# A change to a kernel

A Trainium2 kernel in raw Bass. Each change is traced through the code before it is run; then its result is given, and at the end why.

## The inputs

From the reference program:

~~~python
kernel_name = 'mk_gps_d1_gnn_r8_dc9ed9'
~~~

The reference program's inputs, by name, type and shape:

~~~text
x: float32 [6250, 256]
src: int32 [100000]
dst: int32 [100000]
L0_gnn_W: float32 [256, 256]
L0_gnn_b: float32 [256]
L0_mix_wq: float32 [256, 256]
L0_mix_bq: float32 [256]
L0_mix_wk: float32 [256, 256]
L0_mix_bk: float32 [256]
L0_mix_wv: float32 [256, 256]
L0_mix_bv: float32 [256]
L0_mix_wo: float32 [256, 256]
L0_mix_bo: float32 [256]
L0_ffn_gate_w: float32 [256, 8]
L0_ffn_gate_b: float32 [8]
L0_ffn_w1: float32 [8, 256, 1024]
L0_ffn_b1: float32 [8, 1024]
L0_ffn_w2: float32 [8, 1024, 256]
L0_ffn_b2: float32 [8, 256]
~~~

## The kernel

This version passes the check below. Parts that the changes do not touch are left out, as marked.

~~~python
from contextlib import ExitStack
import concourse.bass as bass
from concourse import mybir
F32 = mybir.dt.float32
F16 = mybir.dt.float16
I32 = mybir.dt.int32
ALU = mybir.AluOpType
ACT = mybir.ActivationFunctionType
AX = mybir.AxisListType.X
P = 128
D = 256
DK = D // P
DX = D + 1
HEADS = 8
HD = D // HEADS
HB = P // HD
N = 6250
NT = -(-N // P)
# ... lines 19 to 21 left out
G = 4
RQ = 7
FIRST = 4
RING = RQ * G
TRIPS = 2
BODY = TRIPS * RQ
IDX = BODY * G
HALF = IDX // 2
EQ = -(-EC // (G * BODY)) * BODY
TURNS = EQ // BODY
ECP = EQ * G
# ... lines 33 to 39 left out
NX = 8
F = 1024
FC = F // P
CAP = 977
SLOTS = 1024
JOBS = SLOTS // P
LO = 2048.0
ROW = D + 4
# ... lines 48 to 54 stand in the diff
BEHIND = 2
T0 = 10
LEAD = 3
END = NT + BEHIND
J0 = END - T0
PLANNED = J0 + LEAD
JB = 4
# ... lines 62 to 68 left out
def gps_block(nc, x, src, dst, gnn_w, gnn_b, wq, bq, wk, bk, wv, bv, wo, bo,
# ... lines 70 to 76 left out
    with ExitStack() as ctx:
        def sb(name, shape, dt=F32):
            return ctx.enter_context(nc.sbuf_tensor(name, shape, dt))
# ... lines 80 to 87 left out
        def upper_of(n):
            upper[0] += n
            assert upper[0] <= NX * FC * D
# ... lines 91 to 106 left out
        shared = sb("shared", [P, FIRST * G * D + NT * DX])
        x0 = FIRST * G * D
        gathered = shared[:, 0:RING * D].bitcast(F16).rearrange("p (s d) -> p s d", d=2 * D)
        groups = gathered.rearrange("p (r g) d -> p r g d", g=G)
        dif = shared[:, 0:NB * D].rearrange("p (b d) -> p b d", d=D)
        xall = shared[:, x0:x0 + NT * DX].rearrange("p (t d) -> p t d", d=DX)
        at = [RING * D]
        def part_of(n):
            at[0] += n
            assert at[0] <= x0 + NT * DX, at[0] - x0 - NT * DX
# ... lines 117 to 120 left out
        jrow = part_of(JB * ROW).rearrange("p (a d) -> p a d", a=JB)
# ... lines 122 to 128 left out
        qr, qe, qf, qn = part_of(D), part_of(D), part_of(D), part_of(D)
# ... lines 130 to 133 left out
        gs = shared[:, set0:set0 + DK * DX].rearrange("p (k n) -> p k n", k=DK)
        gt = shared[:, set0 + 600:set0 + 600 + DK * D].rearrange("p (k n) -> p k n", k=DK)
        ksr = shared[:, set0 + 1200:set0 + 1200 + D]
        kvt = shared[:, set0 + 1500:set0 + 1500 + DK * P].rearrange("p (k n) -> p k n", k=DK)
        early0 = NB * D
        turned_w = shared[:, early0:early0 + 2 * DK * D].rearrange("p (w k n) -> p w k n", w=2, k=DK)
        wide_b = shared[:, early0 + 2 * DK * D:early0 + 2 * DK * D + 3 * DK * P].rearrange("p (w k n) -> p w k n", w=3, k=DK)
        bo_f = shared[:, early0 + 1800:early0 + 1800 + D]
# ... lines 142 to 148 stand in the diff
        gbias = sb("gbias", [P, 2, DK])
        gcon = sb("gcon", [P, 3, NX])
        xgs = sb("xgs", [P, NT, NX])
        std = sb("std", [P, NT])
        bqs = sb("bqs", [P, DK])
        gbs = sb("gbs", [P, NX])
        ident = sb("ident", [P, P])
# ... lines 156 to 162 left out
        eps = sb("eps", [P, 3])
        src_t = sb("src_t", [P, ECP], I32)
        dst_t = sb("dst_t", [P, ECP + (EARLY - 1) * G])
# ... lines 166 to 179 left out
        onehot = sb("onehot", [P, OQ, G, P], F16)
# ... lines 181 to 208 left out
        pQ = bank("pQ")
        pH0 = bank("pH0")
        pH1 = bank("pH1")
        pY = bank("pY")
        pX = bank("pX")
        names = """w_in w_late w_more w_big consts iota_ok ident_ok e_src e_dst e_padded e_f32 e_ps e_copied e_bound e_bt e_lohi
# ... lines 215 to 222 stand in the diff
        landed = [sem(f"landed{j}") for j in range(RQ)]
        x_in = [sem(f"x_in{i}") for i in range(BATCHES)]
        block = ctx.enter_context(nc.Block())
        class Chain:
            def __init__(self, eng, s, at=0):
                self.eng, self.s, self.n, self.at = eng, s, 0, at
# ... lines 229 to 232 left out
            def mark(self, ins):
                ins.then_inc(self.s, 1)
                self.n += 1
            def wait(self):
                self.eng.wait_ge(self.s, self.at + self.n)
        def hold(eng, name):
            eng.sem_inc(S[name], 1)
# ... lines 240 to 247 left out
        def keys_ps(t):
            return (pT, pQ, pX, pY)[t % KB][:, 0:GW]
# ... lines 250 to 259 left out
        def _(sp):
# ... lines 261 to 290 left out
            with nc.allow_non_contiguous_dma(reason="bias columns"):
# ... lines 292 to 297 left out
            for i in range(1, NX):
                sp.dma_start(rows_t[i * JOBS:(i + 1) * JOBS, :, :].rearrange("s p d -> p s d"),
                             empty.rearrange("p (a d) -> p a d", a=1).broadcast_to([P, JOBS, ROW])).then_inc(S["zeroed"], 16)
# ... lines 301 to 303 left out
            def load_res(t, last=False):
                sp.wait_ge(S["tb_ok"], t)
                hold(sp, "sp_hold")
# ... lines 307 to 310 left out
            def store_x1(t, last=False):
                sp.wait_ge(S["x1_ok"], t + 1)
                hold(sp, "sp_hold")
                if last:
                    sp.dma_start(out[(NT - 1) * P:N, :], rows_sb[0:LAST, t % RB, 0:D]).then_inc(S["row_st"], 16)
                else:
                    sp.dma_start(out_t[bass.ds(t, 1), :, :].rearrange("t p d -> p (t d)"),
                                 rows_sb[:, bass.ds(t % RB, 1), 0:D].rearrange("p a d -> p (a d)")).then_inc(S["row_st"], 16)
            def stored(t):
                sp.wait_ge(S["row_st"], t * 16 + 16)
                sp.sem_inc(S["row_stored"], 1)
            def load_rows(j, scattered, first=False):
                sp.wait_ge(S["plan_ok"], j + 1)
                hold(sp, "sp_hold")
# ... lines 325 to 331 stand in the diff
                    hold(sp, "sp_hold")
                sp.dma_start(jrow[:, bass.ds(j % JB, 1), :].rearrange("p a d -> p (a d)"),
                             rows_t[bass.ds(tile, 1), :, :].rearrange("t p d -> p (t d)")).then_inc(S["j_in"], 16)
            def load_weights(j, first=False):
                e = load_plan(sp, j, 1)
                for h, (used, name) in enumerate((("h0_ps", "w1a_in"), ("h1_ps", "w1b_in"))):
                    if not first:
                        sp.wait_ge(S[used], j)
                        hold(sp, "sp_hold")
                    sp.dma_start(w1b[:, h, :, :], w1_v[bass.ds(e * DK, DK), :, h * 512:h * 512 + 512].rearrange("k p f -> p k f")).then_inc(S[name], 16)
            def load_bias(j, first=False):
                e = load_plan(sp, j, 1)
                if not first:
                    sp.wait_ge(S["y_sb"], j)
                    hold(sp, "sp_hold")
                sp.dma_start(b2r, b2[bass.ds(e, 1), :].broadcast_to([P, D])).then_inc(S["b2_in"], 16)
            def step(t, rows=True, weights=True, bias=True):
                if not isinstance(t, int) or 1 <= t <= NT:
                    store_x1(t - 1, isinstance(t, int) and t == NT)
                if rows:
                    load_rows(t - T0 + 2, t * 16 - 16, rows == "first")
                if not isinstance(t, int) or t + 1 < NT:
                    load_res(t + 1, isinstance(t, int) and t + 1 == NT - 1)
                if weights:
                    load_weights(t - T0 + 1, weights == "first")
                if bias:
                    load_bias(t - T0, bias == "first")
                if not isinstance(t, int) or 1 <= t <= NT:
# ... lines 360 to 370 left out
            sp.wait_ge(S["tail_ok"], 1)
# ... lines 372 to 381 left out
            hold(sp, "sp_hold")
            sp.wait_ge(S["zeroed"], 16 * (NX - 1))
        @block.gpsimd
        def _(g):
# ... lines 386 to 390 left out
            g.memset(ident[:, :], 0.0).then_inc(S["consts"], 1)
# ... lines 392 to 394 left out
            g.memset(eps[:, 0:1], EPS).then_inc(S["consts"], 1)
            g.memset(eps[:, 1:2], 1e-6).then_inc(S["consts"], 1)
            g.memset(eps[:, 2:3], float(2 * P)).then_inc(S["consts"], 1)
            g.memset(xall[:, :, D:DX], 1.0).then_inc(S["consts"], 1)
# ... lines 399 to 402 left out
            g.affine_select(out=ident[:, :], in_=ident[:, :], compare_op=ALU.not_equal, fill=1.0, base=0,
# ... lines 404 to 407 left out
            g.dma_start(rows_t[0:JOBS, :, :].rearrange("s p d -> p s d"),
                        empty.rearrange("p (a d) -> p a d", a=1).broadcast_to([P, JOBS, ROW])).then_inc(S["scat_done"], 16)
            g.dma_start(rows_t[NX * JOBS, :, :], empty).then_inc(S["fin_sc"], 16)
            for i in range(BATCHES):
                g.wait_ge(S["ln_rs"], i + 1)
                for t in batch_tiles(i)[0:HALF_B]:
                    g.tensor_scalar(xall[:, t, 0:D], xall[:, t, 0:D], mv[:, t, 0:1], rstd[:, t:t + 1],
                                    ALU.subtract, ALU.mult).then_inc(S["ln_xn"], 1)
# ... lines 416 to 418 left out
                h = n // 2
                with g.If(t[0] < t[1] + h):
                    pick(t, h, f)
                with g.Else():
                    pick((t[0], t[1] + h), n - h, f)
                g.sem_inc(S["pool_hold"], 1)
# ... lines 425 to 431 stand in the diff
                                         fin[:, b, :], None,
                                         bounds_check=N - 1, oob_is_err=False).then_inc(S["fin_sc"], 16)
                pick((g.snap(j % FB), 0), FB, send)
            def event(t, done_r):
                g.wait_ge(S["scat_done"], t * 16 + 16)
                g.sem_inc(S["row_free"], 1)
                g.wait_ge(S["row_ok"], t + 1)
                hold(g, "pool_hold")
                def send(b):
                    g.indirect_dma_start(rows[:, :], bass.IndirectOffsetOnAxis(ap=row_at[:, b:b + 1], axis=0), rows_sb[:, b, :], None,
                                         bounds_check=NX * SLOTS - 1, oob_is_err=False).then_inc(S["scat_done"], 16)
                pick((g.snap(t % RB), 0), RB, send)
                with g.If(T0 - 1 < t):
                    finish(g.snap(done_r))
                    g.reg_add(done_r, done_r, 1)
                    g.sem_inc(S["pool_hold"], 1)
            def load_end(reg, t):
# ... lines 449 to 451 left out
                g.reg_add(reg, reg, -1)
            def events(tile, tend, done_r, f):
                with g.While(lambda: g.snap(tend) < f - LAG):
                    event(g.snap(tile), done_r)
                    g.reg_add(tile, tile, 1)
# ... lines 457 to 464 left out
            def gather(i, q, tile=None, tend=None, done_r=None):
                s = q % RQ
                first = isinstance(i, int) and i == 0
                f = i * BODY + q
                if q % 2 == 0 and not (first and q < RQ):
                    events(tile, tend, done_r, f)
                if q % RQ == 0:
                    g.wait_ge(S["idx_ok"], i * 2 + q // RQ + 1)
                    hold(g, "pool_hold")
                g.wait_ge(S["slots"], f + 1)
                hold(g, "pool_hold")
                for j in range(G):
                    g.indirect_dma_start(gathered[:, s * G + j, :], None, table[:, :],
                                         bass.IndirectOffsetOnAxis(ap=idx[:, q * G + j:q * G + j + 1], axis=0)).then_inc(landed[s], 16)
                if not (first and q == 0):
                    report((s - 1) % RQ, (i * TRIPS + (q - 1) // RQ + 1) * 16 * G)
                if q % RQ == 0:
# ... lines 482 to 490 left out
            with g.register("tile_no") as tile, g.register("tile_end") as tend, g.register("jobs_done") as done_r:
# ... lines 492 to 499 left out
                report(RQ - 1, turns * TRIPS * 16 * G)
                with g.Fori(g.snap(tile), NT) as t:
                    event(t, done_r)
            g.wait_ge(S["tail_ok"], 1)
# ... lines 504 to 507 left out
        def _(a):
# ... lines 509 to 511 left out
            with nc.allow_non_contiguous_dma(reason="bias columns"):
# ... lines 513 to 517 left out
            def std_(i):
                t0, n = i * NB, len(batch_tiles(i))
                a.wait_ge(S["ln_stats"], i + 1)
                a.activation(std[:, t0:t0 + n], mv[:, t0:t0 + n, 1], ACT.Sqrt, bias=eps[:, 0:1]).then_inc(S["ln_std"], 1)
            def columns_out(t):
                a.wait_ge(S["xt_ps"], t + 1)
                a.activation(xts[:, t, :, :].rearrange("p k n -> p (k n)"), turned(t), ACT.Copy).then_inc(S["xt_sb"], 1)
            def high(t):
                normed(a, t)
                a.activation(tall[:, t, 0:D], xall[:, t, 0:D], ACT.Copy).then_inc(S["ln_hi"], 1)
            def low(t):
                a.wait_ge(S["ln_dif"], t + 1)
                a.activation(tall[:, t, D:2 * D], dif[:, t % NB, :], ACT.Copy, scale=LO).then_inc(S["ln_lo"], 1)
            std_(0)
            std_(1)
            for t in range(NT + 2):
# ... lines 534 to 541 left out
                if t == 3 * NB:
                    for w, b in enumerate((pH0, pH1)):
                        a.wait_ge(S["gw_wide"], w + 1)
                        a.activation(turned_w[:, w, :, :].rearrange("p k n -> p (k n)"), b[:, :], ACT.Copy).then_inc(S["gw_sb"], 1)
# ... lines 546 to 555 left out
            for k in range(DK):
                ins = a.activation(gs[:, k, :], (pH0, pH1)[k][:, 0:DX], ACT.Copy)
            ins.then_inc(S["gs_ok"], 1)
            a.wait_ge(S["gt_ps"], 1)
            a.activation(gt[:, :, :].rearrange("p k n -> p (k n)"), pY[:, :], ACT.Copy)
            a.activation(ksr[0:1, :], pX[0:1, 0:D], ACT.Copy).then_inc(S["gt_ok"], 1)
            a.wait_ge(S["m_ps"], 1)
            for k in range(DK):
                a.activation(ms[:, k, :], (pQ, pT)[k][:, 0:GW], ACT.Copy).then_inc(S["ms_ok"], 1)
# ... lines 565 to 567 left out
            def ready(t):
                a.wait_ge(S["rdeg_ok"], t + 1)
                a.sem_inc(S["act_hold"], 1)
                a.activation(ss, pA[:, 0:D], ACT.Copy, scale=rdeg[:, 0:1]).then_inc(S["ah_ok"], 1)
            def count_on(t):
                b = nodes_of(t)
                a.activation(b, b, ACT.Identity, bias=eps[:, 2:3]).then_inc(S["nodes_ok"], 1)
            def query(t, den=True):
                if isinstance(t, int) and t == 0:
                    a.wait_ge(S["qd_ps"], 1)
                else:
                    a.wait_ge(S["qf_ok"], t)
                    a.sem_inc(S["act_hold"], 1)
                    a.wait_ge(S["qd_ps"], t + 1)
                for out_, f in ((qr, ACT.Relu), (qe, ACT.Exp)):
                    for k in range(DK):
# ... lines 584 to 591 stand in the diff
            def softmax(t):
                a.wait_ge(S["nmx_ok"], t + 1)
                a.sem_inc(S["act_hold"], 1)
                a.activation(rows_sb[:, t % RB, C_RSTD:C_NMR + 1], rn[:, :], ACT.Copy)
                a.activation(lg[:, 1, :], lg[:, 0, :], ACT.Exp, bias=sc[:, 4:5], accum_out=sc[:, 5:6]).then_inc(S["ex_ok"], 1)
            def job_rows(j):
                a.wait_ge(S["j_in"], j * 16 + 16)
                a.sem_inc(S["act_hold"], 1)
                a.activation(xj, jrow[:, j % JB, 0:D], ACT.Identity,
                             scale=jrow[:, j % JB, C_RSTD:C_RSTD + 1],
                             bias=jrow[:, j % JB, C_NMR:C_NMR + 1]).then_inc(S["xj_ok"], 1)
            def job_bias(j):
                a.wait_ge(S["b2_in"], j * 16 + 16)
                a.sem_inc(S["act_hold"], 1)
                a.activation(b2r, b2r, ACT.Copy, scale=jrow[:, j % JB, C_PRB:C_PRB + 1]).then_inc(S["b2_ok"], 1)
            def columns(t, node, job):
                a.wait_ge(S["t_ps"], t + 1)
                lo, hi = 0 if node else D, 2 * D if job else D
                a.activation(cols[:, lo:hi], pT[:, lo:hi], ACT.Copy).then_inc(S["t_sb"], 1)
            def hidden(j):
                e = load_plan(a, j, 1)
                for h, (name, ph) in enumerate((("h0_ps", pH0), ("h1_ps", pH1))):
                    a.wait_ge(S[name], j + 1)
                    for c in range(FC // 2):
                        ins = a.activation(hs[:, h * FC // 2 + c, :], ph[:, c * P:(c + 1) * P], ACT.Relu,
                                           bias=b1s[:, bass.ds(e * FC + h * FC // 2 + c, 1)])
                    ins.then_inc(S["h_sb"], 1)
            def step(t, turn=True, work=True, out_=True):
                inner = not isinstance(t, int)
                if inner or t < NT:
                    ready(t)
                if inner or t + 2 < NT:
                    count_on(t)
                if inner or t + 1 < NT:
                    query(t + 1)
                if inner or t < NT:
# ... lines 628 to 630 left out
                if inner or 1 <= t <= NT:
# ... lines 632 to 634 left out
                columns(t, inner or t < NT, turn)
                if out_:
                    job_bias(t - T0 - 1)
                if inner or 1 <= t <= NT:
# ... lines 639 to 649 left out
            a.wait_ge(S["tail_ok"], 1)
# ... lines 651 to 661 left out
        def _(pe):
            pe.wait_ge(S["ident_ok"], 2)
            def turn_edges(a):
                pe.wait_ge(S["e_f32"], a + 1)
                for b in range(EBLK):
                    o = ((pT, pQ), (pX, pY))[a][b // 4][:, (b % 4) * P:(b % 4 + 1) * P]
                    ins = pe.transpose(o, edge_f(a)[:, b, :], ident[:, :])
                ins.then_inc(S["e_ps"], 1)
            def turn(t):
# ... lines 671 to 673 left out
                for k in range(DK):
                    ins = pe.transpose(turned(t)[:, k * P:(k + 1) * P], xall[:, t, k * P:(k + 1) * P], ident[:, :])
                ins.then_inc(S["xt_ps"], 1)
            turn_edges(0)
            for t in range(NT):
# ... lines 679 to 681 left out
                if t == 2 * NB:
                    pe.wait_ge(S["w_in"], 16 * 7)
                    for w, b in ((wgs, pH0), (wos, pH1)):
                        for k in range(DK):
                            for i in range(DK):
                                ins = pe.transpose(b[:, i * D + k * P:i * D + (k + 1) * P], w[:, k, i * P:(i + 1) * P], ident[:, :])
# ... lines 688 to 710 left out
            pe.matmul(pX[0:NT, 0:1], new_row[0:1, 0:NT], ident[0:1, 0:1], start=True, stop=True).then_inc(S["e_newps"], 1)
# ... lines 712 to 716 left out
            for k in range(DK):
                pe.matmul(gp[k][:, 0:DX], zero16, any16[:, 0:DX], start=True, stop=False)
# ... lines 719 to 726 left out
            def sum_keys(t, b, rows_n=P, last=False):
                pe.wait_ge(S["kk_ok"], t + 1)
                for k in range(DK):
                    ins = pe.matmul(gp[k][:, 0:DX], kr[0:rows_n, b, k * P:(k + 1) * P], xall[0:rows_n, t, :], start=False, stop=last)
# ... lines 731 to 733 left out
            with pe.register("held") as at_r, pe.register("pair") as pair_r, pe.register("now") as now_r, pe.register("lo") as lo_r, pe.register("mid") as mid_r, pe.register("last") as last_r:
# ... lines 735 to 739 left out
                def add(f, final, late=False):
                    n = pe.snap(f - pe.snap(lo_r))
                    pe.wait_ge(S["relayed"], f + 1)
                    pe.sem_inc(S["pe_hold"], 1)
                    if late:
                        pe.reg_add(pair_r, pair_r, 1)
                        pe.wait_ge(S["oh_late"], pe.snap(pair_r))
                    for j in range(G):
                        stop = final and j == G - 1
                        m = pe.matmul(pA[:, :], onehot[:, n % OQ, j, :], groups[:, f % RQ, j, :], start=False, stop=stop)
                        if j == G - 1 and not final:
# ... lines 751 to 755 left out
                def sum_start(w, t):
# ... lines 757 to 762 left out
                    with pe.If(at_ < lo):
# ... lines 764 to 766 left out
                        pe.sem_inc(S["pe_hold"], 1)
# ... lines 768 to 770 left out
                    pe.sem_inc(S["pe_hold"], 1)
                def sum_some():
                    now, mid, last = pe.snap(now_r), pe.snap(mid_r), pe.snap(last_r)
                    with pe.If(now < last):
# ... lines 775 to 778 left out
                        pe.reg_add(now_r, now_r, 1)
                        pe.sem_inc(S["pe_hold"], 1)
                def sum_rest():
# ... lines 782 to 784 left out
                    with pe.If(now < early):
                        with pe.Fori(now, early) as f:
                            add(f, False)
                        pe.sem_inc(S["pe_hold"], 1)
                    with pe.If(mid < last + 1):
                        pe.reg_alu(now_r, now_r, mid, ALU.max)
                        inner = pe.snap(now_r)
                        with pe.If(inner < last):
                            with pe.Fori(inner, last) as f:
                                add(f, False, True)
                            pe.sem_inc(S["pe_hold"], 1)
                        pe.reg_add(pair_r, pair_r, 1)
                        pe.wait_ge(S["oh_late"], pe.snap(pair_r))
                        pe.sem_inc(S["pe_hold"], 1)
                    add(last, True)
                    pe.reg_mov(at_r, last)
                def query(t):
                    for m in range(DK):
                        for k in range(DK):
                            ins = pe.matmul(pQ[:, m * P:(m + 1) * P], wqs[:, k, m * P:(m + 1) * P],
                                            xts[:, bass.ds(t, 1), k, :].rearrange("p t n -> p (t n)"),
                                            start=(k == 0), stop=(k == DK - 1))
# ... lines 807 to 814 stand in the diff
                    pe.wait_ge(S["qn_ok"], t + 1)
                    if not isinstance(t, int) or t >= 1:
                        pe.sem_inc(S["pe_hold"], 1)
                        pe.wait_ge(S["px_free"], t)
                    pe.matmul(pX[:, 0:GW], st[:, 0:P], wgs[:, 0, :], start=True, stop=False)
                    pe.matmul(pX[:, 0:D], two16[:, :], bo16[:, :], start=False, stop=False)
                    pe.matmul(pX[:, 0:GW], st[:, P:D], wgs[:, 1, :], start=False, stop=False)
                    for m in range(DK):
                        ins = pe.matmul(pX[:, 0:GW], qn[:, m * P:(m + 1) * P], ms[:, m, :], start=False, stop=(m == DK - 1))
                    return ins
                def count(t):
                    pe.wait_ge(S["oh_ok"], t + 1)
                    if isinstance(t, int) and t == NT - 1:
                        pe.wait_ge(S["px_free"], NT)
# ... lines 829 to 832 left out
                def expert(j):
                    e = load_plan(pe, j, 1)
                    if not isinstance(j, int) or j >= 1:
                        pe.wait_ge(S["y_sb"], j)
                        pe.sem_inc(S["pe_hold"], 1)
                    for c in range(FC):
                        if c % (FC // 2) == 0:
                            pe.wait_ge(S["h_sb"], j * 2 + c // (FC // 2) + 1)
                            pe.sem_inc(S["pe_hold"], 1)
                        ins = pe.matmul(pY[:, 0:D], hs[:, c, :], w2s[:, bass.ds(e * FC * D + c * D, D)], start=(c == 0), stop=(c == FC - 1))
                    ins.then_inc(S["y_ps"], 1)
                def hidden(j):
                    for h in range(2):
                        pe.wait_ge(S["w1b_in" if h else "w1a_in"], j * 16 + 16)
# ... lines 847 to 850 left out
                        ins.then_inc(S["h1_ps" if h else "h0_ps"], 1)
                def turn_sums(t):
                    pe.wait_ge(S["s_ok"], t + 1)
                    pe.sem_inc(S["pe_hold"], 1)
                    for k in range(DK):
                        ins = pe.transpose(pT[:, k * P:(k + 1) * P], ss[:, k * P:(k + 1) * P], ident[:, :])
                    return ins
                def turn_rows(j):
                    pe.wait_ge(S["xj_ok"], j + 1)
                    pe.sem_inc(S["pe_hold"], 1)
                    for k in range(DK):
                        ins = pe.transpose(pT[:, D + k * P:D + (k + 1) * P], xj[:, k * P:(k + 1) * P], ident[:, :])
                    return ins
                def step(t, turn=True, work=True, out_=True):
                    inner = not isinstance(t, int)
                    if inner or 1 <= t <= NT:
                        ins = project_sum(t - 1)
                    else:
                        pe.wait_ge(S["t_sb"], t)
                    if inner or 2 <= t:
                        ins = count(t - 2)
                    if inner or t >= 1:
                        ins.then_inc(S["px_ps"], 1)
                    if inner or t < NT:
                        pe.wait_ge(S["qf_ok"], t + 1)
                        pe.sem_inc(S["pe_hold"], 1)
                        if inner or t + 1 < NT:
                            query(t + 1)
                        divisor(t).then_inc(S["qd_ps"], 1)
                    if out_:
                        expert(t - T0 - 1)
                    if work:
                        hidden(t - T0)
                    if inner or t < NT:
                        ins = turn_sums(t)
# ... lines 886 to 891 stand in the diff
                sum_start(load_span(0), 0)
                for t in range(KB - 1):
                    project(t)
                for t in range(NT):
                    if t + KB - 1 < NT:
                        project(t + KB - 1)
                    rows_n, last = (LAST, True) if t == NT - 1 else (P, False)
                    sum_keys(t, t % KB, rows_n, last)
                    if t == RING_X:
                        pe.wait_ge(S["kv_used"], t + KB + 1)
                        pe.sem_inc(S["slots"], RQ - FIRST)
# ... lines 903 to 905 left out
                for i in range(DK):
                    for k in range(DK):
                        pe.transpose(pY[:, i * D + k * P:i * D + (k + 1) * P], gs[:, k, i * P:(i + 1) * P], ident[:, :])
                for k in range(DK):
                    ins = pe.transpose(pX[0:1, k * P:(k + 1) * P], gs[:, k, D:DX], ident[:, :])
# ... lines 911 to 923 left out
                for k in range(DK):
                    ins = pe.matmul((pQ, pT)[k][:, 0:GW], kvt[:, k, :], wos[:, k, :], start=True, stop=True)
# ... lines 926 to 928 left out
                query(0).then_inc(S["qd_ps"], 1)
# ... lines 930 to 943 left out
                pe.wait_ge(S["tail_ok"], 1)
                n = pe.value_load(tail_n, min_val=LEAD, max_val=NX * JOBS)
                with pe.Fori(0, n - 1) as i:
                    j = i + J0
                    expert(j - 1)
                    pe.wait_ge(S["t_sb"], i + END)
                    pe.sem_inc(S["pe_hold"], 1)
                    hidden(j)
                    turn_rows(j + 1).then_inc(S["t_ps"], 1)
                end = pe.value_load(last_job, min_val=J0, max_val=J0 + NX * JOBS)
                expert(n + (J0 - 2))
                pe.wait_ge(S["t_sb"], end + (END - J0))
                pe.sem_inc(S["pe_hold"], 1)
# ... lines 957 to 959 left out
        def _(v):
# ... lines 961 to 968 left out
            c.mark(v.memset(ks[:, :, :], 0.0))
# ... lines 970 to 977 left out
            def edge_limits():
# ... lines 979 to 982 left out
                c.mark(v.memset(dst_t[:, ECP:ECP + (EARLY - 1) * G], 0.0))
                c.mark(v.tensor_scalar(wts[0:1, :], iota_row[0:1, 0:NX + 1], -1.0, float(NX + 1), ALU.mult, ALU.add))
                c.mark(v.tensor_scalar(pst[0:1, 1, :], iota_row[0:1, 0:NX + 1], float(JOBS), None, ALU.mult))
# ... lines 986 to 1001 left out
            def gate_columns():
# ... lines 1003 to 1010 left out
                c.wait()
# ... lines 1012 to 1029 left out
            for i in range(BATCHES):
                t0, n = i * NB, len(batch_tiles(i))
                v.wait_ge(S["ln_std"], i + 1)
                v.reciprocal(rstd[:, t0:t0 + n], std[:, t0:t0 + n]).then_inc(S["ln_rs"], 1)
                v.wait_ge(S["ln_rs"], i + 1)
                for t in batch_tiles(i)[HALF_B:]:
                    v.tensor_scalar(xall[:, t, 0:D], xall[:, t, 0:D], mv[:, t, 0:1], rstd[:, t:t + 1],
                                    ALU.subtract, ALU.mult).then_inc(S["ln_xv"], 1)
# ... lines 1038 to 1061 left out
            c.wait()
            spread = lambda ap: ap.rearrange("p (a n) -> p a n", a=1).broadcast_to([P, NT, NX])
# ... lines 1064 to 1067 left out
            c(v.tensor_scalar(thr, iota_row[:, 0:NT], float(P), None, ALU.mult))
            def wide(ap):
                return ap.rearrange("p (a b) -> p a b", a=1).broadcast_to([P, NT, EBLK])
            thr_w = thr.rearrange("p (t a) -> p t a", a=1).broadcast_to([P, NT, EBLK])
# ... lines 1072 to 1077 left out
            c(v.tensor_tensor(m0, m0, wide(ids_lo), ALU.mult))
            c(v.tensor_tensor(m1, m1, wide(ids_hi), ALU.mult))
# ... lines 1080 to 1088 left out
            c.mark(v.tensor_scalar(lohi[:, 0:1], lohi[:, 0:1], 1.0 / G, -(G - 1) / (2.0 * G), ALU.mult, ALU.add))
            c(v.tensor_scalar(lohi[:, 1:2], lohi[:, 1:2], 1.0 / G, (G - 1) / (2.0 * G), ALU.mult, ALU.add))
# ... lines 1091 to 1101 left out
            c(v.tensor_scalar(base_row[0:1, 0:NT], pT[0:1, 0:NT], float(EQ), None, ALU.mult))
            c.mark(v.tensor_tensor(new_row[0:1, 0:NT], lh_row[0:1, 1, 0:NT], lh_row[0:1, 0, 0:NT], ALU.subtract))
            c(v.tensor_tensor(lh_row[0:1, 0, 0:NT], lh_row[0:1, 0, 0:NT], base_row[0:1, 0:NT], ALU.add))
            c.mark(v.scalar_tensor_tensor(words[0:1, 0:NT], lh_row[0:1, 0, 0:NT], float(PACK), new_row[0:1, 0:NT], ALU.mult, ALU.add))
# ... lines 1106 to 1108 left out
            c(v.tensor_scalar(rounds, base_row[0:1, NT - 1:NT], 1.0 / BODY, float(TURNS), ALU.mult, ALU.add))
# ... lines 1110 to 1112 left out
            c.wait()
            def keys(t, b):
                v.wait_ge(S["k_ps"], t + 1)
                c.mark(v.scalar_tensor_tensor(xgs[:, t, :], keys_ps(t)[:, D:GW], std[:, t:t + 1], xgs[:, t, :], ALU.mult, ALU.add))
# ... lines 1117 to 1120 left out
            K = {"agg_c": 4, "share_c": 1, "x1_c": 2, "tb_c": 1, "route_c": 7, "place_c": 8, "plan_c": 8, "post_c": 5}
            def part(name, t):
                return Chain(v, S[name], t * K[name])
            with v.register("pair_v") as pair_r, v.register("first") as first_r, v.register("early_end") as mid_r, v.register("end") as end_r, v.register("first_n") as first_n, v.register("early_n") as mid_n, v.register("size") as size_r, v.register("size_n") as size_n, v.register("used") as used_r, v.register("need") as need_r:
                v.reg_mov(pair_r, 0)
                v.reg_mov(used_r, 0)
                def one_hot(ch, t):
                    g = v.snap(ch - v.snap(first_r))
                    v.wait_ge(S["oh_slots"], v.snap(need_r))
                    v.reg_add(need_r, need_r, 1)
                    v.tensor_tensor(onehot[:, g % OQ, :, :],
                                    nodes_of(t).rearrange("p (a n) -> p a n", a=1).broadcast_to([P, G, P]),
                                    dst_t[:, bass.ds(ch % EQ * G, G)].rearrange("p (g a) -> p g a", a=1).broadcast_to([P, G, P]),
                                    ALU.is_equal).then_inc(S["oh_late"], 1)
                    v.reg_add(pair_r, pair_r, 1)
# ... lines 1136 to 1138 left out
                def load_ends(t):
                    v.load((first_n, mid_n, size_n), ends[0:1, :, bass.ds(t, 1)])
                def take_ends():
                    v.reg_mov(first_r, first_n)
                    v.reg_mov(mid_r, mid_n)
                    v.reg_alu(size_r, size_n, 1, ALU.max)
                    v.reg_alu(end_r, first_r, size_r, ALU.add)
                    v.reg_alu(need_r, used_r, 1, ALU.add)
                def early(t):
                    ch = v.snap(first_r)
                    v.tensor_tensor(onehot[:, :, :, :].rearrange("p q g n -> p (q g) n"),
                                    nodes_of(t).rearrange("p (a n) -> p a n", a=1).broadcast_to([P, EARLY * G, P]),
                                    dst_t[:, bass.ds(ch % EQ * G, EARLY * G)].rearrange("p (g a) -> p g a", a=1).broadcast_to([P, EARLY * G, P]),
                                    ALU.is_equal).then_inc(S["oh_ready"], 1)
                def some():
                    mid, end = v.snap(mid_r), v.snap(end_r)
                    with v.If(mid < end):
                        one_hot(mid, 0)
                        v.reg_add(mid_r, mid_r, 1)
                        v.sem_inc(S["dve_hold"], 1)
                def late(t):
                    mid, end = v.snap(mid_r), v.snap(end_r)
                    with v.If(mid < end):
# ... lines 1162 to 1198 stand in the diff
                    assert k.n == K["agg_c"]
                    v.reciprocal(rdeg[:, :], deg[:, :]).then_inc(S["rdeg_ok"], 1)
                def combine(t):
                    v.wait_ge(S["ah_ok"], t + 1)
                    hold(v, "dve_hold")
                    v.scalar_tensor_tensor(ss, pA[:, D:2 * D], rdeg[:, 1:2], ss, ALU.mult, ALU.add).then_inc(S["s_ok"], 1)
                def residual(t):
                    k = part("tb_c", t)
                    v.wait_ge(S["rdeg_ok"], t + 1)
                    hold(v, "dve_hold")
                    v.wait_ge(S["xr_in"], t * 16 + 16)
                    hold(v, "dve_hold")
                    k.mark(v.scalar_tensor_tensor(tg[:, :], gcon[:, 2, :], mask[:, 0:1], xgs[:, t, :], ALU.mult, ALU.add))
                    assert k.n == K["tb_c"]
                    v.scalar_tensor_tensor(tb, bgb, mask[:, 0:1], xres, ALU.mult, ALU.add).then_inc(S["tb_ok"], 1)
                def node_out(t):
                    k = part("x1_c", t)
                    v.wait_ge(S["tb_ok"], t + 1)
                    hold(v, "dve_hold")
                    v.wait_ge(S["tb_c"], t + 1)
                    hold(v, "dve_hold")
                    v.wait_ge(S["row_stored"], t + 1)
                    hold(v, "dve_hold")
                    v.wait_ge(S["row_free"], t + 1)
                    hold(v, "dve_hold")
                    v.wait_ge(S["px_ps"], t + 1)
                    hold(v, "dve_hold")
                    v.tensor_tensor(rows_sb[:, t % RB, 0:D], pX[:, 0:D], tb, ALU.add).then_inc(S["x1_ok"], 1)
                    k.mark(v.tensor_tensor(lg[:, 4, :], pX[:, D:GW], tg[:, :], ALU.add))
                    v.wait_ge(S["x1_ok"], t + 1)
                    hold(v, "dve_hold")
                    k(v.bn_stats(stats[:, 0, 0, :], rows_sb[:, t % RB, 0:D]))
                    assert k.n == K["x1_c"]
                    hold(v, "dve_hold")
                    v.bn_aggr(sc[:, 0:2], stats[:, 0, 0, :]).then_inc(S["st_ok"], 1)
                def route(t):
                    k = part("route_c", t)
                    v.wait_ge(S["sd_ok"], t + 1)
                    hold(v, "dve_hold")
                    k(v.reciprocal(rn[:, 0:1], sd[:, 0:1]))
                    k(v.scalar_tensor_tensor(rn[:, 1:2], sc[:, 0:1], -1.0, rn[:, 0:1], ALU.mult, ALU.mult))
                    k(v.scalar_tensor_tensor(lg[:, 2, :], gcon[:, 0, :], rn[:, 1:2], gbs[:, :], ALU.mult, ALU.add))
                    k(v.scalar_tensor_tensor(lg[:, 0, :], lg[:, 4, :], rn[:, 0:1], lg[:, 2, :], ALU.mult, ALU.add))
                    k(v.tensor_reduce(sc[:, 3:4], lg[:, 0, :], AX, ALU.max))
                    v.tensor_scalar(sc[:, 4:5], sc[:, 3:4], -1.0, None, ALU.mult).then_inc(S["nmx_ok"], 1)
                    k(v.scalar_tensor_tensor(lg[:, 2, :], lg[:, 0, :], sc[:, 3:4], expert_m8[:, :], ALU.is_ge, ALU.mult))
                    k(v.tensor_reduce(sc[:, 6:7], lg[:, 2, :], AX, ALU.min))
                    v.tensor_scalar(oh16[:, :], expert_m8[:, :], sc[:, 6:7], None, ALU.is_equal).then_inc(S["oh_ok"], 1)
                    assert k.n == K["route_c"]
                def place(t):
                    k = part("place_c", t)
                    v.wait_ge(S["oh_ok"], t + 1)
                    hold(v, "dve_hold")
                    v.wait_ge(S["ex_ok"], t + 1)
                    hold(v, "dve_hold")
                    k.mark(v.reciprocal(rows_sb[:, t % RB, C_PRB:C_PRB + 1], sc[:, 5:6]))
                    v.wait_ge(S["px_ps"], t + 2)
                    hold(v, "dve_hold")
                    k(v.tensor_tensor(lg[:, 3, :], pX[:, GW:GW + NX], oh16[:, :], ALU.mult))
# ... lines 1258 to 1260 left out
                    k.mark(v.tensor_scalar(sc[:, 9:10], sc[:, 7:8], float(CAP), BIG, ALU.is_gt, ALU.mult))
                    k(v.scalar_tensor_tensor(sc[:, 8:9], sc[:, 6:7], float(SLOTS), sc[:, 7:8], ALU.mult, ALU.add))
                    k(v.scalar_tensor_tensor(row_at[:, bass.ds(t % RB, 1)], sc[:, 8:9], float(NX * SLOTS - 1), sc[:, 9:10], ALU.add, ALU.add))
                    assert k.n == K["place_c"], k.n
                    v.sem_inc(S["row_ok"], 1)
                def plan(j, least=float(P)):
                    k = part("plan_c", j)
                    k(v.scalar_tensor_tensor(pend[0:1, 0:NX], pX[0:1, GW + NX:GW + 2 * NX], float(CAP), pst[0:1, 0, 0:NX], ALU.min, ALU.subtract))
                    k(v.scalar_tensor_tensor(ptmp[0:1, 0, :], pend[0:1, :], least, wts[0:1, :], ALU.is_ge, ALU.mult))
                    k(v.tensor_reduce(pout[0:1, 0:1], ptmp[0:1, 0, :], AX, ALU.max))
                    k(v.tensor_scalar(psel[0:1, :], wts[0:1, :], pout[0:1, 0:1], None, ALU.is_equal))
                    k(v.tensor_tensor(ptmp[0:1, :, :], pst[0:1, 1:3, :],
                                      psel[0:1, :].rearrange("p (a n) -> p a n", a=1).broadcast_to([1, 2, NX + 1]), ALU.mult))
                    k.mark(v.scalar_tensor_tensor(pst[0:1, 0, 0:NX], psel[0:1, 0:NX], float(P), pst[0:1, 0, 0:NX], ALU.mult, ALU.add))
                    k(v.tensor_reduce(pout[0:1, 2:4], ptmp[0:1, :, :], AX, ALU.add))
                    k(v.tensor_tensor(pst[0:1, 1, 0:NX], psel[0:1, 0:NX], pst[0:1, 1, 0:NX], ALU.add))
                    assert k.n == K["plan_c"], k.n
                    v.tensor_copy(planw[0:1, bass.ds(j % PB * 2, 2)], pout[0:1, 2:4]).then_inc(S["plan_ok"], 1)
                def post(j):
                    k = part("post_c", j)
                    y1, mask, yc = y[:, 0, :], y[:, 1, :].bitcast(I32), y[:, 2, :]
                    same = fin[:, j % FB, :]
                    v.wait_ge(S["y_ps"], j + 1)
                    v.sem_inc(S["dve_hold"], 1)
                    v.wait_ge(S["b2_ok"], j + 1)
                    v.sem_inc(S["dve_hold"], 1)
                    v.scalar_tensor_tensor(y1, pY[:, 0:D], jrow[:, j % JB, C_PRB:C_PRB + 1], b2r, ALU.mult, ALU.add).then_inc(S["y_sb"], 1)
                    v.wait_ge(S["y_sb"], j + 1)
                    v.sem_inc(S["dve_hold"], 1)
                    v.wait_ge(S["fin_free"], j + 1)
                    v.sem_inc(S["dve_hold"], 1)
                    k.mark(v.tensor_scalar(mask, y1, 0.0, 0.0, ALU.mult, ALU.is_equal))
                    k.mark(v.tensor_scalar(yc, y1, 1.0e4, -1.0e4, ALU.min, ALU.max))
                    k(v.tensor_tensor(same, y1, y1, ALU.is_equal))
                    k(v.tensor_tensor(yc, yc, same, ALU.mult))
                    hold(v, "dve_hold")
                    k(v.copy_predicated(yc, mask, y1))
# ... lines 1298 to 1316 stand in the diff
                        plan(t - T0 + LEAD, 1.0 if isinstance(t, int) and t == END - 1 else float(P))
                    if inner or t >= 1:
                        v.sem_inc(S["px_free"], 1)
                    if inner or t < NT:
                        shares(t)
                    if inner or t + 1 < NT:
                        queries(t + 1)
                    if inner or t < NT:
                        residual(t)
                    if inner or 1 <= t <= NT:
# ... lines 1327 to 1329 left out
                load_ends(0)
                take_ends()
                load_ends(1)
# ... lines 1333 to 1338 left out
                        features(t - 2, (t - 2) % KB)
                        if t - 2 in TICKS:
                            some()
                c.wait()
                v.wait_ge(S["gs_ok"], 1)
                c.mark(v.memset(kvt[:, :, :], 0.0))
# ... lines 1345 to 1351 stand in the diff
                for k in range(DK):
                    for h in range(HB):
                        r = slice(h * HD, (h + 1) * HD)
                        c.mark(v.tensor_copy(kvt[r, k, r], pT[r, k * P + h * HD:k * P + (h + 1) * HD]))
                c.wait()
                v.sem_inc(S["kvt_ok"], 1)
                some()
                v.wait_ge(S["ms_ok"], 2)
                v.wait_ge(S["zeroed"], 16 * (NX - 1))
                v.wait_ge(S["scat_done"], 16)
                v.wait_ge(S["bg_in"], 16)
# ... lines 1363 to 1369 stand in the diff
                step(0, False, False)
                step(1, False, False)
                with v.Fori(2, T0 - LEAD) as t:
                    step(t, False, False)
                with v.Fori(T0 - LEAD, T0 + 1) as t:
                    step(t, True, False)
# ... lines 1376 to 1379 left out
                c.wait()
                c(v.scalar_tensor_tensor(lg[0:1, 0, :], pX[0:1, GW + NX:GW + 2 * NX], float(CAP), pst[0:1, 0, 0:NX], ALU.min, ALU.subtract))
                c(v.tensor_scalar(lg[0:1, 0, :], lg[0:1, 0, :], 1.0 / P, (P - 1) / (2.0 * P), ALU.mult, ALU.add))
# ... lines 1383 to 1387 left out
                v.sem_inc(S["tail_ok"], 1)
# ... lines 1389 to 1417 left out
~~~

## The check

Each version is built for the chip and then run in the instruction-level simulator with its race detector on. The run must end, and the outputs must be finite and agree with the reference within bounds. A version can fail by a data race, a semaphore race, a deadlock, NaN or inf, wrong values, a read of memory that it has not written, or a refusal by the build. The simulator fills memory that was never written with NaN and refuses most reads of bytes that still belong to an earlier tile.

## Change 1, to the kernel above

~~~diff
--- before.py
+++ after.py
@@ -48,7 +48,7 @@
 C_RSTD, C_NMR, C_PRB, C_TOK = D, D + 1, D + 2, D + 3
 RB = 6
 RING_X = -(-(RQ - FIRST) * G * D // DX) - 1
-LAG = RQ - 2
+LAG = RQ
 KB = 4
 HALF_B = NB // 2
 TICKS = [t for t in range(RING_X, NT) if t % 3]
@@ -142,7 +142,8 @@
         b1s = sb("b1s", [P, NX * FC])
         wqs = sb("wqs", [P, DK, D])
         wgs = sb("wgs", [P, DK, GW])
-        ks = sb("ks", [P, DK, P])
+        ks = sb("ks", [P, DK, HEADS])
+        rden = sb("rden", [P, HEADS])
         gws = sb("gws", [P, DK, NX])
         bo16 = sb("bo16", [33, D], F16)
         two16 = sb("two16", [33, P], F16)
@@ -215,8 +216,8 @@
           e_rowps e_row e_newps e_new e_baseps spans_ok idx_ok x_pad zeroed tab_st rows_z ln_stats ln_std ln_rs ln_xn ln_xv
           xt_ps xt_sb ln_hi ln_dif ln_lo gw_wide gw_sb gc_in gc_ps gc_ok k_ps kb_ok ke_ok kk_ok kv_used gs_ok gt_ps gt_ok
           kvt_ps kvt_ok m_ps ms_ok bg_in slots relayed oh_slots oh_ready oh_late agg_done rdeg_ok ah_ok s_ok xr_in tb_ok
-          qd_ps qe_ok qf_ok dn_ok qn_ok px_ps px_free t_ps t_sb x1_ok st_ok sd_ok nmx_ok ex_ok oh_ok row_ok row_st
-          row_stored row_free scat_done plan_ok tail_ok w1a_in w1b_in b2_in b2_ok j_in j_free xj_ok h0_ps h1_ps h_sb y_ps y_sb
+          qd_ps qe_ok qf_ok rd_ok dn_ok rx_ps qn_ok px_ps px_free t_ps t_sb x1_ok st_ok sd_ok nmx_ok ex_ok oh_ok row_ok row_st
+          row_stored row_free scat_done plan_ok tail_ok w1a_in w1b_in b2_in b2_ok j_in xj_ok h0_ps h1_ps h_sb y_ps y_sb
           fin_ok fin_sc fin_free dve_c agg_c share_c x1_c tb_c route_c place_c plan_c post_c nodes_ok sp_hold act_hold dve_hold
           pool_hold pe_hold""".split()
         S = {n: sem(n) for n in names}
@@ -325,7 +326,7 @@
                 tile = load_plan(sp, j, 0)
                 sp.wait_ge(S["scat_done"], scattered)
                 hold(sp, "sp_hold")
-                sp.wait_ge(S["j_free"], j + 1)
+                sp.wait_ge(S["fin_ok"], j + 1)
                 hold(sp, "sp_hold")
                 if not first:
                     sp.wait_ge(S["xj_ok"], j)
@@ -425,7 +426,7 @@
             def finish(j):
                 g.wait_ge(S["fin_sc"], j * 16 + 16)
                 g.sem_inc(S["fin_free"], 1)
-                g.wait_ge(S["fin_ok"], j + 1)
+                g.wait_ge(S["fin_ok"], j + 1 + JB)
                 hold(g, "pool_hold")
                 def send(b):
                     g.indirect_dma_start(out[:, :], bass.IndirectOffsetOnAxis(ap=jtok[:, b:b + 1], axis=0),
@@ -584,8 +585,10 @@
                         ins = a.activation(out_[:, k * P:(k + 1) * P], pQ[:, k * P:(k + 1) * P], f, bias=bqs[:, k:k + 1])
                 ins.then_inc(S["qe_ok"], 1)
             def divisor(t):
-                a.wait_ge(S["qd_ps"], t + 2)
-                a.activation(qn, pQ[:, D:2 * D], ACT.Identity, bias=eps[:, 1:2]).then_inc(S["dn_ok"], 1)
+                a.wait_ge(S["rd_ok"], t + 1)
+                a.sem_inc(S["act_hold"], 1)
+                each = rden[:, :].rearrange("p (h a) -> p h a", a=1).broadcast_to([P, HEADS, HD])
+                a.activation(qn.rearrange("p (h d) -> p h d", h=HEADS), each, ACT.Copy).then_inc(S["dn_ok"], 1)
             def deviation(t):
                 a.wait_ge(S["st_ok"], t + 1)
                 a.activation(sd[:, 0:1], sc[:, 1:2], ACT.Sqrt, bias=eps[:, 0:1]).then_inc(S["sd_ok"], 1)
@@ -807,8 +810,14 @@
                     return ins
                 def divisor(t):
                     for m in range(DK):
-                        ins = pe.matmul(pQ[:, D + m * P:D + (m + 1) * P], ks[:, m, :], qf[:, m * P:(m + 1) * P], start=True, stop=True)
+                        ins = pe.matmul(pQ[:, D:D + HEADS], qf[:, m * P:(m + 1) * P], ks[:, m, :], start=(m == 0), stop=(m == DK - 1))
                     return ins
+                def spread(t):
+                    pe.wait_ge(S["dn_ok"], t + 1)
+                    pe.sem_inc(S["pe_hold"], 1)
+                    for m in range(DK):
+                        ins = pe.transpose(pQ[:, D + m * P:D + (m + 1) * P], qn[:, m * P:(m + 1) * P], ident[:, :])
+                    ins.then_inc(S["rx_ps"], 1)
                 def project_sum(t):
                     pe.wait_ge(S["t_sb"], t + 1)
                     pe.sem_inc(S["pe_hold"], 1)
@@ -886,6 +895,8 @@
                     if turn:
                         ins = turn_rows(t - T0 + 1)
                     ins.then_inc(S["t_ps"], 1)
+                    if inner or t < NT:
+                        spread(t)
                     if inner or t + 1 < NT:
                         sum_start(load_span(t + 1), t + 1)
                         sum_rest()
@@ -1162,37 +1173,45 @@
                         one_hots(mid, end, t)
                         v.sem_inc(S["dve_hold"], 1)
                 def next_tile(t):
-                    v.reg_add(used_r, used_r, size_r)
-                    take_ends()
-                    if not isinstance(t, int) or t > 0:
-                        v.wait_ge(S["nodes_ok"], t)
-                        hold(v, "dve_hold")
                     early(t + 1)
+                    if not isinstance(t, int) or t + 2 < NT:
+                        load_ends(t + 2)
                 def queries(t):
                     if not isinstance(t, int) or t > 0:
                         v.wait_ge(S["qn_ok"], t)
                         hold(v, "dve_hold")
                     v.wait_ge(S["qe_ok"], t + 1)
                     v.scalar_tensor_tensor(qf, qe, 1.0, qr, ALU.min, ALU.add).then_inc(S["qf_ok"], 1)
+                def divisors(t):
+                    k = part("share_c", t)
+                    v.wait_ge(S["qd_ps"], t + 2)
+                    hold(v, "dve_hold")
+                    if not isinstance(t, int) or t + 1 < NT:
+                        v.wait_ge(S["qe_ok"], t + 2)
+                        hold(v, "dve_hold")
+                    k(v.tensor_scalar(rden[:, :], pQ[:, D:D + HEADS], 1e-6, None, ALU.add))
+                    assert k.n == K["share_c"]
+                    v.reciprocal(rden[:, :], rden[:, :]).then_inc(S["rd_ok"], 1)
                 def shares(t):
-                    k = part("share_c", t)
                     v.wait_ge(S["qf_ok"], t + 1)
                     hold(v, "dve_hold")
-                    v.wait_ge(S["dn_ok"], t + 1)
-                    hold(v, "dve_hold")
-                    k.mark(v.reciprocal(qn, qn))
-                    if not isinstance(t, int) or t + 2 < NT:
-                        load_ends(t + 2)
-                    k.wait()
-                    assert k.n == K["share_c"]
-                    v.tensor_tensor(qn, qf, qn, ALU.mult).then_inc(S["qn_ok"], 1)
-                def degrees(t):
+                    v.wait_ge(S["rx_ps"], t + 1)
+                    hold(v, "dve_hold")
+                    v.tensor_tensor(qn, qf, pQ[:, D:2 * D], ALU.mult).then_inc(S["qn_ok"], 1)
+                def degrees(t, more):
                     k = part("agg_c", t)
                     v.wait_ge(S["agg_done"], t + 1)
                     hold(v, "dve_hold")
                     counts = pD[:, :].rearrange("p (g n) -> p g n", g=G)
-                    k(v.tensor_tensor_reduce(out=counts, in0=counts, in1=ident[:, :].rearrange("p (a n) -> p a n", a=1).broadcast_to([P, G, P]),
+                    k.mark(v.tensor_tensor_reduce(out=counts, in0=counts, in1=ident[:, :].rearrange("p (a n) -> p a n", a=1).broadcast_to([P, G, P]),
                                              scale=1.0, scalar=0.0, op0=ALU.mult, op1=ALU.add, accum_out=cnt[:, 0:1]))
+                    if more:
+                        v.reg_add(used_r, used_r, size_r)
+                        take_ends()
+                        if not isinstance(t, int) or t > 0:
+                            v.wait_ge(S["nodes_ok"], t)
+                            hold(v, "dve_hold")
+                    k.wait()
                     k.mark(v.tensor_scalar(mask[:, :], cnt[:, 0:1], 1.0, None, ALU.min))
                     k.mark(v.tensor_scalar(deg[:, 0:1], cnt[:, 0:1], 1.0, None, ALU.max))
                     k(v.tensor_scalar(deg[:, 1:2], cnt[:, 0:1], 1.0, LO, ALU.max, ALU.mult))
@@ -1298,19 +1317,19 @@
                     assert k.n == K["post_c"], k.n
                     v.tensor_copy(jtok[:, bass.ds(j % FB, 1)], jrow[:, j % JB, C_TOK:C_TOK + 1])
                     v.tensor_tensor(fin[:, j % FB, :], yc, jrow[:, j % JB, 0:D], ALU.add).then_inc(S["fin_ok"], 1)
-                    v.wait_ge(S["fin_ok"], j + 1)
-                    v.sem_inc(S["j_free"], 1)
                 def step(t, planned=True, job=True):
                     inner = not isinstance(t, int)
                     if inner or t < NT:
                         late(t)
-                        degrees(t)
+                        degrees(t, inner or t + 1 < NT)
                     if inner or t + 1 < NT:
                         next_tile(t)
                     if inner or t < NT:
                         combine(t)
                     if inner or 1 <= t <= NT:
                         node_out(t - 1)
+                    if inner or t < NT:
+                        divisors(t)
                     if inner or t >= 2:
                         place(t - 2)
                     if planned:
@@ -1345,7 +1364,7 @@
                 for k in range(DK):
                     for h in range(HB):
                         r = slice(h * HD, (h + 1) * HD)
-                        c.mark(v.tensor_copy(ks[r, k, r], gs[r, k, D:DX].broadcast_to([HD, HD])))
+                        c.mark(v.tensor_copy(ks[r, k, k * HB + h:k * HB + h + 1], gs[r, k, D:DX]))
                 c.wait()
                 some()
                 v.wait_ge(S["kvt_ps"], 1)
@@ -1363,7 +1382,7 @@
                 v.sem_inc(S["row_stored"], RB)
                 v.sem_inc(S["row_free"], RB - 1)
                 v.sem_inc(S["fin_free"], FB - 1)
-                v.sem_inc(S["j_free"], JB)
+                v.sem_inc(S["fin_ok"], JB)
                 c(v.tensor_scalar(rows_sb[:, RB - 1, C_TOK:C_TOK + 1], chunk_id[:, 0:1], float(-P), None, ALU.add))
                 queries(0)
                 some()
~~~

### Trace

1. Hunks in order.
 - `LAG` goes from 5 to 7. It is used in the Pool `events` test.
 - `ks` shrinks from [P,2,128] to [P,2,8], and `rden` [P,8] is new.
 - Semaphores `rd_ok` and `rx_ps` are added, `j_free` goes.
 - SP `load_rows` waits on `fin_ok`. Pool `finish` waits for `j + 1 + JB`.
 - ACT `divisor` copies `rden`, broadcast, into `qn` after `rd_ok`.
 - PE `divisor` writes pQ[:, 256:264], with `qf` stationary. New PE `spread` transposes `qn` into pQ[:, 256:512], after `t_ps`.
 - DVE: `take_ends` moves from `next_tile` into `degrees`, and `load_ends` from `shares` into `next_tile`. `divisors` is new, and `shares` reads pQ.
 - DVE `post` loses a wait and an increment, the `ks` fill changes, and `fin_ok` starts at JB.

2. Does the new algebra equal the old? Out[node, c] = sum over m of qf_m^T ks_m. The fill puts `gs[r, k, D:DX]` at column `k * HB + h`, with HB = 4. Feature k*128+h*32+d belongs to head 4k+h. `qn.rearrange("p (h d)", h=HEADS)` places head 4k+h at columns k*128+h*32 onward. The transpose of block m then gives [feature, node], the layout of `qf`. The add of 1e-6 and the reciprocal stay. Values agree.

3. Is every element of `ks` and `rden` written before use? `v.memset(ks[:, :, :], 0.0)` covers the smaller tile, and sixteen partition starts at 0/32/64/96 minus duplicates give eight [32,1] copies, the old count. `rden` is written whole by `tensor_scalar`, then inverted in place after `k(...)` waits `share_c` at t+1. K["share_c"] is 1 and `k.n` is 1; `shares` no longer takes from that chain. Closed.

4. Are operands legal? `tensor_scalar` has one PSUM input. `shares` has one PSUM and one SBUF input, within the Trainium skill's limit on PSUM inputs for the Vector engine. Matmul outputs stay in one bank: 8 columns, and 128 per transpose. ACT reads a step-0 free dimension and writes 256 SBUF elements. No operand breaks a rule.

5. Does the start flag damage an open group in pQ? Query groups close with `stop=(k == DK - 1)` before `divisor`. Its m=0 start clears the bank's bits but not the data, as the Trainium skill states for PSUM. The m=1 matmul accumulates where m=0 set bits. `spread` comes after the group is finished and read, so nothing accumulates across it.

6. Do two engines meet in bank pQ? In step t PE issues `query(t + 1)`, then `divisor(t)`, raising `qd_ps` to t+2 (1 came from `query(0)`). ACT then reads columns 0:256 and signals `qe_ok` t+2. DVE `divisors` waits for both `qd_ps` t+2 and `qe_ok` t+2, so its read follows ACT's. At t = NT-1 there is no next query, and the second wait is skipped. `spread` waits `dn_ok`, which follows `rd_ok`. DVE `shares` waits `rx_ps` t+1. PE's next pQ write, `query(t + 2)`, follows `project_sum(t)`, which waits `qn_ok` t+1. Every hand-over is signalled.

7. Who still reads `qn` when ACT writes it? PE `project_sum(t - 1)` reads it at step t, before `divisor(t)` in the same stream. Matmuls complete in program order by the Trainium skill, so `qd_ps` t+2 covers that read. It reaches ACT through `rd_ok`. The `shares` write follows PE's transposes by `rx_ps`. Overwriting `rden` at t+1 follows ACT's read by `dn_ok`, `rx_ps` and the DVE wait in `shares(t)`. `qf` is rewritten only after `qn_ok`, hence after PE's stationary read. Closed.

8. Can the new loop PE, DVE, ACT, PE close on itself? For t = 0: `qf_ok` 1 lets PE issue `query(1)` and `divisor(0)`, so `qd_ps` is 2. ACT `query(1)` needs `qf_ok` 1 and `qd_ps` 2. DVE passes `degrees(0)` and `combine(0)`, then `divisors(0)`. PE meanwhile needs `s_ok` 1 from `combine(0)`, signals `t_ps`, and waits `dn_ok` 1 from ACT. For t = 20: DVE reaches `divisors(20)` after `node_out(19)`, needing `px_ps` 20, raised by PE in step 20 before `divisor(20)`. It needs no later action of ACT's `divisor(20)`. At t = 48 (NT = 49) the same order holds without the next query. DVE `place(t-2)` needs `px_ps` t, already raised, and `ex_ok` t-1 from the previous step. ACT's call site is in left-out lines 628-634 or 639-649; the printed dependencies of `divisors(t)` include only `ready(t)` and `query(t + 1)` of ACT's step t, both ahead of those lines.

9. Does moving `take_ends` spoil a reader? `late(t)` uses the old `mid_r` and `end_r` and precedes `degrees(t)`. `early(t + 1)` then needs the new `first_r`. `load_ends(t + 2)` overwrites `first_n` only after `take_ends` copied it. `more` equals the condition on `next_tile`, and the `nodes_ok` wait stays before `early`. The one-hot slots were released by `agg_done` t+1. Same values reach the same places.

10. Does `fin_ok` carry both meanings? Start 4. `load_rows(0..3)` waits 1 to 4 and passes at once, as `j_free` did. `load_rows(4)` waits 5, met by `post(0)`. `finish(0)` waits 0+1+4 = 5, also `post(0)`. For j = 10: load waits 11, `post(6)`, whose slot 10%4 = 2 matches. Every increment is DVE's, in order. The final `fin` add is the last reader of `jrow` and follows the `jtok` copy on the strict FIFO queue.

11. Does the removed DVE wait in `post` guard anything else? The next `post` writes `yc`, read by the last `fin` add. Before that it waits `y_sb` j+2, incremented by its own `scalar_tensor_tensor`, issued after that add. `y1` itself was last read by `copy_predicated`, waited by `k`, and `same` uses another FB slot. Closed by the `y_sb` wait.

12. Can `LAG = 7` deadlock the ring of 7? Gather f waits for the slot of chunk f-7, while an event is issued once `tend < f - 7`. `place(k)` runs in DVE step k+2, so `tend` for event k should be the last chunk of tile k+2; the lines loading it are left out. The tightest user is `load_rows` of SP step t: it needs event t-3, so end(t-1) < f-7. Its rows are needed by PE in step t+1, when PE has consumed through tile t+1. Pool is then stopped near f = end(t+1)+7, or +8 if the last chunk is not kept. With the even-q test one chunk earlier, the condition asks end(t-1) < end(t+1)-1. It holds while two tiles span at least two chunks of 512 edges. How the edges are spread over the tiles is not printed, so this is not proved.

13. Does the row buffer tighten it? `node_out(t - 1)` needs `row_free` t: 5 initial, so event t-6 begun, with end(t-4) < f-7. That now also gates `spread(t)` and the sums of t+1, but PE has released nearly through end(t). Four tiles of slack remain. Later events wait for less that is ungathered than before, so the pool side only relaxes.

14. Weighing. Nothing printed fails. The riskiest new access is DVE's read of pQ[:, D:D+8] beside ACT's reads of the same bank, closed by `v.wait_ge(S["qe_ok"], t + 2)`. The remaining doubt is a hang from `LAG` in step 12, or from an unseen ACT position. The forecast is a pass.

Verdict before the run: it passes the check (chance of passing: 84 in 100).

### Result

The version passed the check. It also gave the right result on a Trainium2 chip.

## Why change 1 passed

A near version failed with a data race:

~~~text
PsumBankConflict: PSUM bank conflict (core 0): DVE READ(pQ) and the earlier Activation READ(pQ) both use PSUM bank 3, partitions 0-31, and nothing orders them: the earlier instruction is Activation instruction #291 and engine DVE is only synchronized with Activation instructions through #286.
Prior Instruction I-3705 : ACT Activation out=[dt.float32@shared_set+15264:[[16689, 128], [1, 128]]] in=[dt.float32@pQ_set+128:[[512, 128], [1, 128]], dt.float32@bqs_set+1:[[2, 128], [1, 1]], 1, 0] func=ActivationFunctionType.Exp  update:S[qe_ok]++1
[cut]
~~~

From that version to this one:

~~~diff
--- before.py
+++ after.py
@@ -1187,4 +1187,7 @@
                     v.wait_ge(S["qd_ps"], t + 2)
                     hold(v, "dve_hold")
+                    if not isinstance(t, int) or t + 1 < NT:
+                        v.wait_ge(S["qe_ok"], t + 2)
+                        hold(v, "dve_hold")
                     k(v.tensor_scalar(rden[:, :], pQ[:, D:D + HEADS], 1e-6, None, ALU.add))
                     assert k.n == K["share_c"]
@@ -1324,7 +1327,8 @@
                     if inner or t < NT:
                         combine(t)
-                        divisors(t)
                     if inner or 1 <= t <= NT:
                         node_out(t - 1)
+                    if inner or t < NT:
+                        divisors(t)
                     if inner or t >= 2:
                         place(t - 2)
~~~

The easiest place to break was bank `pQ`. The increment `divisor(t).then_inc(S["qd_ps"], 1)` comes after `query(t + 1)` in PE's stream. It lets ACT start its Relu and Exp reads of `pQ[:, k * P:(k + 1) * P]`, and it also lets DVE start `divisors(t)`, which reads `pQ[:, D:D + HEADS]`. The columns differ, but bank and partitions are the same. The Trainium skill's PSUM page says that two engines collide there, read against read included.

The near version waited only for `qd_ps` at t+2. Its message names the ACT Exp at `pQ` offset 128, the k = 1 activation that updates `qe_ok`, and a DVE read of `pQ`, likely the `tensor_scalar` into `rden`. The added `v.wait_ge(S["qe_ok"], t + 2)` orders exactly this pair. For t = 48 there is no next query, and `query(48)` was finished before `qf_ok` reached 49.

The rest of the hand-over also holds. PE's `spread` waits `dn_ok`, which follows `rd_ok`, and DVE's `shares` waits `rx_ps`. PE's `query(t + 2)` follows `project_sum(t)`, which waits `qn_ok` at t+1. Moving `divisors` below `node_out` is a matter of order; the printed waits do not need it for this pair.

The trace in hindsight. The forecast was right. Step 6 decided it, and its last paragraph of risk, in step 14, names the very line that the near version lacked. One false count: step 3 says "sixteen partition starts at 0/32/64/96 minus duplicates". The loops over DK = 2 and HB = 4 give eight copies on four distinct starts; its total of eight is right. Steps 8 and 12 rested in part on left-out lines: ACT's call of `divisor` and the lines that load `tend`. The pass settles both hang doubts for the tested inputs only; other edge distributions were not run.

To carry over. When a change gives a second engine a read of a PSUM bank, check that it waits for the other engine's reads there, and not only for the matmul that released both.
